# A change to a kernel

A Trainium2 kernel in raw Bass. Each change is traced through the code before it is run; then its result is given, and at the end why.

## The reference

~~~python
import numpy as np
import jax
import jax.numpy as jnp
def _softmax(x, axis=-1):
    return jax.nn.softmax(x, axis=axis)
def _gelu(x):
    return jax.nn.gelu(x, approximate=True)
def _silu(x):
    return jax.nn.silu(x)
def _sigmoid(x):
    return jax.nn.sigmoid(x)
def _layernorm(x, axis=-1, eps=1e-05):
    m = jnp.mean(x, axis=axis, keepdims=True)
    v = jnp.var(x, axis=axis, keepdims=True)
    return (x - m) / jnp.sqrt(v + eps)
def _scatter_add(tgt, idx, src, axis=0):
    return tgt.at[idx].add(src)
def _segment_sum(src, seg, n):
    return jax.ops.segment_sum(src, seg, n)
kernel_name = 'mk_prb_d1_jaxref_r8_5c60a5'
def setup_inputs(seed: int=0):
    np.random.seed(seed)
    _w = jnp.asarray
    def _L0_attn_setup():
        import jax, jax.numpy as jnp
        import numpy as np
        import math
        DIM = 128
        NUM_HEADS = 16
        HEAD_DIM = DIM // NUM_HEADS
        BATCH = 4
        SEQ = 512
        def _feature_map(x, R):
            x = x / math.sqrt(HEAD_DIM)
            proj = jnp.einsum('bhnd,dm->bhnm', x, R)
            sq_norm = jnp.sum(x * x, axis=-1, keepdims=True)
            return jnp.exp(proj - 0.5 * sq_norm)
        key = jax.random.key(seed)
        ks = jax.random.split(key, 10)
        s = 1.0 / math.sqrt(DIM)
        return {'x': jax.random.normal(ks[0], (BATCH, SEQ, DIM), dtype=jnp.float32), 'Wq': jax.random.normal(ks[1], (DIM, DIM), dtype=jnp.float32) * s, 'bq': jax.random.normal(ks[2], (DIM,), dtype=jnp.float32) * 0.01, 'Wk': jax.random.normal(ks[3], (DIM, DIM), dtype=jnp.float32) * s, 'bk': jax.random.normal(ks[4], (DIM,), dtype=jnp.float32) * 0.01, 'Wv': jax.random.normal(ks[5], (DIM, DIM), dtype=jnp.float32) * s, 'bv': jax.random.normal(ks[6], (DIM,), dtype=jnp.float32) * 0.01, 'Wo': jax.random.normal(ks[7], (DIM, DIM), dtype=jnp.float32) * s, 'bo': jax.random.normal(ks[8], (DIM,), dtype=jnp.float32) * 0.01, 'R': jax.random.normal(ks[9], (HEAD_DIM, HEAD_DIM), dtype=jnp.float32) * 0.4}
    _L0_attn_in = _L0_attn_setup()
    def _L0_ffn_setup():
        import jax, jax.numpy as jnp
        import numpy as np
        B, N, C, F, E, K = (2, 256, 128, 512, 8, 2)
        key = jax.random.key(seed)
        k = jax.random.split(key, 6)
        xavier1 = float(np.sqrt(6.0 / (C + F)))
        xavier2 = float(np.sqrt(6.0 / (F + C)))
        return {'x': jax.random.normal(k[0], (B, N, C), dtype=jnp.float32), 'router_w': jax.random.normal(k[1], (E, C), dtype=jnp.float32) * 0.01, 'w1': jax.random.uniform(k[2], (E, F, C), dtype=jnp.float32, minval=-xavier1, maxval=xavier1), 'b1': jnp.zeros((E, F), dtype=jnp.float32), 'w2': jax.random.uniform(k[3], (E, C, F), dtype=jnp.float32, minval=-xavier2, maxval=xavier2), 'b2': jnp.zeros((E, C), dtype=jnp.float32)}
    _L0_ffn_in = _L0_ffn_setup()
    _d = {'L0_attn_x': _L0_attn_in['x'], 'L0_attn_Wq': _L0_attn_in['Wq'], 'L0_attn_bq': _L0_attn_in['bq'], 'L0_attn_Wk': _L0_attn_in['Wk'], 'L0_attn_bk': _L0_attn_in['bk'], 'L0_attn_Wv': _L0_attn_in['Wv'], 'L0_attn_bv': _L0_attn_in['bv'], 'L0_attn_Wo': _L0_attn_in['Wo'], 'L0_attn_bo': _L0_attn_in['bo'], 'L0_attn_R': _L0_attn_in['R'], 'L0_ffn_router_w': _L0_ffn_in['router_w'], 'L0_ffn_w1': _L0_ffn_in['w1'], 'L0_ffn_b1': _L0_ffn_in['b1'], 'L0_ffn_w2': _L0_ffn_in['w2'], 'L0_ffn_b2': _L0_ffn_in['b2']}
    _x0 = _d['L0_attn_x']
    _d['L0_attn_x'] = jax.random.normal(jax.random.fold_in(jax.random.key(seed), 1), (16, 256, 128), dtype=_x0.dtype)
    del _x0
    return _d
def reference(L0_attn_x, L0_attn_Wq, L0_attn_bq, L0_attn_Wk, L0_attn_bk, L0_attn_Wv, L0_attn_bv, L0_attn_Wo, L0_attn_bo, L0_attn_R, L0_ffn_router_w, L0_ffn_w1, L0_ffn_b1, L0_ffn_w2, L0_ffn_b2):
    def _L0_attn_ref(x, Wq, bq, Wk, bk, Wv, bv, Wo, bo, R):
        import jax, jax.numpy as jnp
        import numpy as np
        import math
        DIM = 128
        NUM_HEADS = 16
        HEAD_DIM = DIM // NUM_HEADS
        BATCH = 4
        SEQ = 512
        def _feature_map(x, R):
            x = x / math.sqrt(HEAD_DIM)
            proj = jnp.einsum('bhnd,dm->bhnm', x, R)
            sq_norm = jnp.sum(x * x, axis=-1, keepdims=True)
            return jnp.exp(proj - 0.5 * sq_norm)
        b, n, _ = x.shape
        h, d = (NUM_HEADS, HEAD_DIM)
        def split_heads(t):
            return t.reshape(b, n, h, d).transpose(0, 2, 1, 3)
        q = split_heads(x @ Wq.T + bq)
        k = split_heads(x @ Wk.T + bk)
        v = split_heads(x @ Wv.T + bv)
        q_prime = _feature_map(q, R)
        k_prime = _feature_map(k, R)
        kv = jnp.einsum('bhnd,bhne->bhde', k_prime, v)
        z = 1.0 / (jnp.sum(q_prime, axis=-1) + 1e-08)
        out = jnp.einsum('bhnd,bhde,bhn->bhne', q_prime, kv, z)
        out = out.transpose(0, 2, 1, 3).reshape(b, n, DIM)
        return out @ Wo.T + bo
    def _L0_ffn_ref(x, router_w, w1, b1, w2, b2):
        import jax, jax.numpy as jnp
        import numpy as np
        B, N, C, F, E, K = (2, 256, 128, 512, 8, 2)
        Bb, Nn, Cc = x.shape
        x_flat = x.reshape(-1, Cc)
        logits = jnp.einsum('tc,ec->te', x_flat, router_w)
        probs = jax.nn.softmax(logits, axis=-1)
        top_w, top_idx = jax.lax.top_k(probs, K)
        top_w = top_w / (jnp.sum(top_w, axis=-1, keepdims=True) + 1e-09)
        h = jnp.einsum('tc,efc->tef', x_flat, w1) + b1[None]
        h = jax.nn.relu(h)
        y = jnp.einsum('tef,ecf->tec', h, w2) + b2[None]
        sel = jnp.take_along_axis(y, top_idx[:, :, None], axis=1)
        out = jnp.einsum('tkc,tk->tc', sel, top_w)
        return out.reshape(Bb, Nn, Cc)
    x = L0_attn_x
    xn = _layernorm(x, axis=-1)
    x = x + _L0_attn_ref(xn, L0_attn_Wq, L0_attn_bq, L0_attn_Wk, L0_attn_bk, L0_attn_Wv, L0_attn_bv, L0_attn_Wo, L0_attn_bo, L0_attn_R) + _L0_ffn_ref(xn, L0_ffn_router_w, L0_ffn_w1, L0_ffn_b1, L0_ffn_w2, L0_ffn_b2)
    return x
_drawn_inputs = setup_inputs
def setup_inputs(seed=0):
    import zlib
    import numpy as np
    out = dict(_drawn_inputs(seed))
    spreads = {'L0_ffn_b1': (0.0, 0.8), 'L0_ffn_b2': (0.0, 0.8)}
    factors = {'L0_attn_bq': 31.113, 'L0_attn_bk': 8.0, 'L0_attn_bo': 58.347}
    for name, (base, spread) in spreads.items():
        noise = np.random.default_rng([zlib.crc32(name.encode()), seed]).standard_normal(out[name].shape)
        drawn = base * np.exp(spread * noise) if base else spread * noise
        out[name] = jnp.asarray(drawn.astype(out[name].dtype))
    for name, factor in factors.items():
        out[name] = (out[name] * factor).astype(out[name].dtype)
    return out
~~~

## The kernel

This version passes the check below. Parts that the changes do not touch are left out, as marked.

~~~python
from contextlib import ExitStack
import concourse.bass as bass
from concourse import mybir
F32 = mybir.dt.float32
F16 = mybir.dt.float16
BF16 = mybir.dt.bfloat16
I32 = mybir.dt.int32
ALU = mybir.AluOpType
ACT = mybir.ActivationFunctionType
AX = mybir.AxisListType
ds = bass.ds
P = 128
C = 128
HEADS, HD = 16, 8
E, F = 8, 512
FC = F // P
WS = 16.0
RS = 1024.0
Q, K, V, PQ, PK = range(5)
def build(nc, x, wq, wk, wqT, wkT, wvT, woT, bq, bk, bv, bo, R, rwT, w1T, b1, w2T, b2, out):
    T = x.shape[0] * x.shape[1]
    NJ = T // P
    GT = 4
    GN = GT * P
    NG = NJ // GT
    NT = 2 * T // P + E
    PAIRS = 2 * T
    assert NT % 4 == 0 and x.shape[1] == 2 * P
    x_rows = x.rearrange("b n c -> (b n) c")
    out_rows = out.rearrange("b n c -> (b n) c")
    RW = 2 * C + 8
    slot_dram = nc.dram_tensor("slot_dram", [NT * P, RW], F16).ap()
    y_dram = nc.dram_tensor("y_dram", [PAIRS + 4 * P, C], F32).ap()
    with ExitStack() as ctx:
        def sb(name, shape, dt=F32):
            return ctx.enter_context(nc.sbuf_tensor(name, shape, dt))
        def sem(name):
            return ctx.enter_context(nc.semaphore(name))
        bank = [ctx.enter_context(nc.psum_tensor(f"bank{i}", [P, 512], F32)) for i in range(8)]
        xin = sb("xin", [P, NJ, C])
        xs = sb("xs", [P, NJ, RW], F16)
        xT = sb("xT", [P, 2, T], F16)
        xg = sb("xg", [P, NT, RW], F16)
        WSET = 4 * F + P + C
        wsets = sb("wsets", [P, E * WSET], F16)
        wv = wsets[:, :].rearrange("p (e n) -> p e n", e=E)
        w1h, w1l, w2h, w2l = (wv[:, :, i * F:(i + 1) * F] for i in range(4))
        b1_rows = wv[:, :, 4 * F:4 * F + P]
        b2_rows = wv[:, :, 4 * F + P:]
        wraw = sb("wraw", [P, E * F])
        wraw2 = sb("wraw2", [P, E * F])
        early = xg[:, :, :].rearrange("p t c -> p (t c)")
        b1_raw = early[:, 0:2048].bitcast(F32).rearrange("p (e f) -> p e f", e=E)
        b2_raw = early[:, 2048:4096].bitcast(F32).rearrange("p (e f) -> p e f", e=E)
        b1_hi = early[:, 4096:5120].rearrange("p (e f) -> p e f", e=E)
        b2_hi = early[:, 5120:6144].rearrange("p (e f) -> p e f", e=E)
        fill = early[:, 6144:6144 + 4 * RW].rearrange("p (u c) -> p u c", u=4)
        wnat = sb("wnat", [P, 2, C])
        w3 = sb("w3", [P, 3, C])
        wo_sb = sb("wo_sb", [P, C])
        WH = sb("WH", [P, 5, C], F16)
        WL = sb("WL", [P, 5, C], F16)
# ... lines 63 to 70 left out
        bo_bc = sb("bo_bc", [P, C])
        kb_rows = sb("kb_rows", [P, C], F16)
        kb_hi = sb("kb_hi", [P, C], F16)
        id16 = sb("id16", [P, P], F16)
        id32 = sb("id32", [P, P])
        ones16 = sb("ones16", [P, P], F16)
        onesb = sb("onesb", [P, P], BF16)
        before = sb("before", [P, P], BF16)
        blk = sb("blk", [P, HEADS, HD])
        negblk = sb("negblk", [P, C])
        chunk_of = sb("chunk_of", [P, FC, P], F16)
        rank8 = sb("rank8", [P, E])
        iota_t = sb("iota_t", [P, NT + 4])
        t_const = sb("t_const", [P, NJ], I32)
        ones_row = sb("ones_row", [P, E * NJ])
        HJ = NJ // 2
# ... lines 87 to 114 left out
        gate2 = sb("gate2", [P, NJ])
# ... lines 116 to 123 left out
        base = sb("base", [P, E])
# ... lines 125 to 138 left out
        NUM = C + HEADS
# ... lines 140 to 146 left out
        wset = [xs_free[:, i * WSET:(i + 1) * WSET] for i in range(3)] + [free2[:, 4096:4096 + WSET]]
        names = """consts rw_in wsmall_in biases_in w1_in w2_in filled
            stats sd_ready xn_ready hi_ready lo_ready xT_tr xT_ready
            rw_ready rblk_ready folded bpq_ready biases_split w_hi w_lo
            logits counts took_ready exp_in exp_out slots_known experts_known dve
            q_proj k_proj q_expo k_expo v_proj kv_sum nums o_trans wo_out
            q_sq k_sq q_feat k_feat v_ready kv_ready o_ready oT_ready acc_ready
            rows_landed slots_tr slots_ready set_ready h_ready hh_ready hl_ready y_ready y_out y_free
            summed stored""".split()
        S = {n: sem(n) for n in names}
        x_in = [sem(f"x_in{i}") for i in range(4)]
        place_in = [sem(f"place_in{i}") for i in range(4)]
        scatter_in = [sem(f"scatter_in{i}") for i in range(4)]
        rows_in = [sem(f"rows_in{i}") for i in range(NT // 8)]
        y_in = [sem(f"y_in{i}") for i in range(4)]
        block = ctx.enter_context(nc.Block())
        NW, NB = 7, 8
        XQ = NJ // 4
        at = {}
        @block.gpsimd
        def _(po):
            n = [0]
            def made(name, ins):
                ins.then_inc(S["consts"], 1)
                n[0] += 1
                at[name] = n[0]
                po.wait_ge(S["consts"], n[0])
            def select(name, t, op, basev, pattern, cm, fill_value):
                made(name, po.affine_select(out=t, in_=t, compare_op=op, fill=fill_value, base=basev, pattern=pattern,
                                            channel_multiplier=cm))
# ... lines 177 to 186 left out
            def low_parts(first, end):
                for g in range(first, end):
                    po.wait_ge(S["hi_ready"], g + 1)
                    tiles = slice(g * GT, (g + 1) * GT)
                    po.tensor_tensor(xs[:, tiles, C:2 * C], xn[:, g % (NG // 2), :, :], xs[:, tiles, 0:C],
                                     ALU.subtract).then_inc(S["lo_ready"], 1)
# ... lines 193 to 209 left out
            select("headof", kvm[:, :, C:], ALU.is_ge, HD - 1, [[0, 2], [HD, HEADS]], -1, 0.0)
            made("id32", po.memset(id32[:, :], 0.0))
            select("id32", id32[:, :], ALU.not_equal, 0, [[-1, P]], 1, 1.0)
            made("iota_t", po.iota(iota_t[:, :], [[1, NT + 4]], base=-2, channel_multiplier=0, **imp))
            made("b_rows", po.memset(b1_rows, 0.0))
            made("b_rows", po.memset(b2_rows, 0.0))
            made("chunk_of", po.memset(chunk_of[:, :, :], 0.0))
            select("chunk_of", chunk_of[:, :, :], ALU.not_equal, 0, [[-1, FC], [0, P]], 1, 1.0)
            select("chunk_of", chunk_of[:, :, :], ALU.not_equal, -32, [[-1, FC], [0, P]], 1, 1.0)
            made("t_const", po.iota(t_const[:, :], [[0, NJ]], base=T, channel_multiplier=0))
            po.wait_ge(S["filled"], 64)
            po.wait_ge(S["slots_known"], 1)
# ... lines 222 to 233 left out
            for t in range(NT):
                if t >= 4:
                    po.wait_ge(scatter_in[t % 4], t // 4 * 16)
                    po.sem_inc(S["y_free"], 1)
                po.wait_ge(S["y_out"], t + 1)
                po.indirect_dma_start(out=y_dram, out_offset=bass.IndirectOffsetOnAxis(ap=xg[:, t, 2 * C:2 * C + 2].bitcast(I32), axis=0),
                                      in_=yb[:, t % 4, :], in_offset=None).then_inc(scatter_in[t % 4], 16)
        @block.sync
        def _(sp):
            for i in range(4):
                sp.dma_start(xin[:, i * XQ:(i + 1) * XQ, :],
                             x_rows[i * XQ * P:(i + 1) * XQ * P].rearrange("(j p) c -> p j c", p=P)).then_inc(x_in[i], 16)
            for dst, src in ((bqk[:, 0:1], bq), (bqk[:, 1:2], bk), (bv_bc[:, :], bv.partition_broadcast(P)),
                             (bo_bc[:, :], bo.partition_broadcast(P)), (b1_raw[0:4, :, :], b1), (b1_raw[32:36, :, :], b1),
                             (b2_raw[0:1, :, :], b2), (b2_raw[32:33, :, :], b2)):
                sp.dma_start(dst, src).then_inc(S["biases_in"], 16)
            sp.dma_start(wraw[:, :], w1T).then_inc(S["w1_in"], 16)
            sp.dma_start(wraw2[:, :], w2T).then_inc(S["w2_in"], 16)
            sp.wait_ge(S["consts"], at["fill"])
            slots_v = slot_dram.rearrange("(r u p) c -> u p r c", u=4, p=P)
            for u in range(4):
                sp.dma_start(slots_v[u], fill[:, u, :].unsqueeze(1).to_broadcast([P, NT // 4, RW])).then_inc(S["filled"], 16)
            for u in range(4):
                sp.wait_ge(place_in[u], 16 * (2 * NJ // 4))
            sp.wait_ge(S["biases_split"], 1)
            for i in range(NT // 8):
                sp.dma_start(xg[:, i * 8:(i + 1) * 8, :],
                             slot_dram[i * 8 * P:(i + 1) * 8 * P].rearrange("(t p) c -> p t c", p=P)).then_inc(rows_in[i], 16)
            for i in range(NT // 8):
                sp.wait_ge(rows_in[i], 16)
                sp.sem_inc(S["rows_landed"], 8)
            for i in range(4):
                sp.wait_ge(scatter_in[i], 16 * (NT // 4))
            sp.wait_ge(S["w_lo"], 2 * NG)
            for i in range(4):
                for k, dst in ((0, wraw), (1, wraw2)):
                    rows = y_dram[k * T + i * XQ * P:k * T + (i + 1) * XQ * P]
                    sp.dma_start(dst[:, i * XQ * C:(i + 1) * XQ * C].rearrange("p (j c) -> p j c", c=C),
                                 rows.rearrange("(j p) c -> p j c", p=P)).then_inc(y_in[i], 16)
            for i in range(4):
                sp.wait_ge(S["summed"], (i + 1) * XQ)
                sp.dma_start(out_rows[i * XQ * P:(i + 1) * XQ * P].rearrange("(j p) c -> p j c", p=P),
                             xin[:, i * XQ:(i + 1) * XQ, :]).then_inc(S["stored"], 16)
            sp.wait_ge(S["stored"], 64)
        @block.scalar
        def _(ac):
            ac.dma_start(rw_raw[:, :], rwT).then_inc(S["rw_in"], 16)
            for dst, src in ((r_rep[:, :], R), (wnat[:, 0, :], wq), (wnat[:, 1, :], wk), (w3[:, 0, :], wqT),
                             (w3[:, 1, :], wkT), (w3[:, 2, :], wvT), (wo_sb[:, :], woT)):
                ac.dma_start(dst, src).then_inc(S["wsmall_in"], 16)
            def deviation(h):
                ac.wait_ge(S["stats"], h + 1)
                ac.activation(sd[:, :], veps[:, :], ACT.Sqrt).then_inc(S["sd_ready"], 1)
            def high(g):
                ac.wait_ge(S["xn_ready"], g + 1)
                b = g % (NG // 2)
                ac.activation(xs[:, ds(g * GT, GT), 0:C], xn[:, ds(b, 1), :, :].rearrange("p a j c -> p (a j) c"),
                              ACT.Copy).then_inc(S["hi_ready"], 1)
            def transposed(g, b):
                ac.wait_ge(S["xT_tr"], g + 1)
                ac.activation(xT[:, :, ds(g * GN, GN)],
                              bank[b][:, :].bitcast(F16).rearrange("p (s n) -> p s n", s=2), ACT.Copy).then_inc(S["xT_ready"], 1)
# ... lines 296 to 303 left out
            def weights_high(g):
                for i, raw in ((0, wraw), (2, wraw2)):
                    ac.activation(wsets[:, g * WSET + i * F:g * WSET + (i + 1) * F], raw[:, g * F:(g + 1) * F], ACT.Copy,
                                  scale=WS).then_inc(S["w_hi"], 1)
            def square(ready, g, dst, b, done):
                ac.wait_ge(ready, g + 1)
                ac.activation(dst, bank[0][:, :], ACT.Square, scale=1.0 / WS, bias=bqk[:, b:b + 1]).then_inc(done, 1)
            def features(g):
                ac.wait_ge(S["q_expo"], g + 1)
                ac.activation(qf[:, :], bank[1][:, :], ACT.Exp, scale=1.0 / WS, bias=bpq[:, 0:1]).then_inc(S["q_feat"], 1)
                ac.wait_ge(S["k_expo"], g + 1)
                ac.activation(kf[:, :, :].rearrange("p j c -> p (j c)"), bank[2][:, :], ACT.Exp, scale=1.0 / WS).then_inc(S["k_feat"], 1)
            def attended(g):
                ac.wait_ge(S["o_trans"], g + 1)
                ac.activation(oT[:, :], bank[7][:, :], ACT.Copy).then_inc(S["oT_ready"], 1)
            def squares(g):
                square(S["q_proj"], g, q2[:, :], 0, S["q_sq"])
                square(S["k_proj"], g, k2[:, :], 1, S["k_sq"])
# ... lines 322 to 333 left out
            ac.wait_ge(S["exp_in"], 2)
            ac.activation(ex[:, :, :], dlt[:, :, :], ACT.Exp, scale=1.0 / RS).then_inc(S["exp_out"], 1)
            ac.activation(ex2[:, :], d2[:, :], ACT.Exp, scale=1.0 / RS).then_inc(S["exp_out"], 1)
            def rows(t, b):
                ac.wait_ge(S["slots_tr"], t + 1)
                ac.activation(xgT[:, b, :, :].rearrange("p s c -> p (s c)"), bank[b][:, 0:P].bitcast(F16), ACT.Copy).then_inc(S["slots_ready"], 1)
            def hidden(t, b):
                ac.wait_ge(S["h_ready"], t + 1)
                ac.activation(hh[:, b, :], bank[2 + b][:, :], ACT.Relu).then_inc(S["hh_ready"], 1)
            def output(t, u, wait_free=True):
                ac.wait_ge(S["y_ready"], t + 1)
                if wait_free:
                    ac.wait_ge(S["y_free"], t - 3)
                ac.activation(yb[:, u, :], bank[4 + u % 2][:, 0:C], ACT.Copy, scale=1.0 / (WS * WS)).then_inc(S["y_out"], 1)
            rows(0, 0)
            rows(1, 1)
            hidden(0, 0)
            for t in range(4):
                rows(t + 2, t % 2)
                hidden(t + 1, (t + 1) % 2)
                output(t, t, wait_free=False)
            with ac.Fori(1, NT // 4 - 1) as r:
                for u in range(4):
                    rows(r * 4 + u + 2, u % 2)
                    hidden(r * 4 + u + 1, (u + 1) % 2)
                    output(r * 4 + u, u)
            for t in range(NT - 4, NT):
                if t + 2 < NT:
                    rows(t + 2, t % 2)
                if t + 1 < NT:
                    hidden(t + 1, (t + 1) % 2)
                output(t, t % 4)
        @block.vector
        def _(ve):
            n = [0]
            def step(ins):
                ins.then_inc(S["dve"], 1)
                n[0] += 1
                ve.wait_ge(S["dve"], n[0])
# ... lines 373 to 415 left out
            def first_max(src, m, pick, t0, t1):
                def over_e(a):
                    return a[:, t0:t1].unsqueeze(2).to_broadcast([P, t1 - t0, E])
                src, pick, eq_, sc_ = (a[:, t0:t1, :] for a in (src, pick, eq, sc))
                step(ve.tensor_reduce(m[:, t0:t1], src, AX.X, ALU.max))
                step(ve.tensor_tensor(eq_, src, over_e(m), ALU.is_equal))
                step(ve.tensor_tensor(sc_, eq_, rank8[:, :].unsqueeze(1).to_broadcast([P, t1 - t0, E]), ALU.mult))
                step(ve.tensor_reduce(mx[:, t0:t1], sc_, AX.X, ALU.max))
                step(ve.tensor_tensor(pick, sc_, over_e(mx), ALU.is_equal))
# ... lines 425 to 451 left out
            def values(g):
                ve.wait_ge(S["v_proj"], g + 1)
                ve.tensor_tensor(vv[:, :, :], bank[3][:, :].rearrange("p (j c) -> p j c", j=GT),
                                 bv_bc[:, :].unsqueeze(1).to_broadcast([P, GT, C]), ALU.add).then_inc(S["v_ready"], 1)
            def residual(g):
                ve.wait_ge(S["wo_out"], g + 1)
                ve.tensor_tensor(xin[:, ds(g * GT, GT), :], bank[7][:, :].rearrange("p (j c) -> p j c", j=GT),
                                 xin[:, ds(g * GT, GT), :], ALU.add).then_inc(S["acc_ready"], 1)
            def weights_low(g):
                ve.wait_ge(S["w_hi"], g * 2 + 2)
                for i, raw in ((0, wraw), (2, wraw2)):
                    hi, lo = (wsets[:, ds(g * WSET + (i + s) * F, F)] for s in range(2))
                    ve.scalar_tensor_tensor(lo, raw[:, ds(g * F, F)], WS, hi, ALU.mult, ALU.subtract).then_inc(S["w_lo"], 1)
            def key_values(g):
                ve.wait_ge(S["kv_sum"], g + 1)
                ve.scalar_tensor_tensor(kvm[:, :, 0:C], bank[4][:, 0:2 * C].rearrange("p (b c) -> p b c", b=2), 1.0 / WS,
                                        blk[:, :, :].rearrange("p h d -> p (h d)").unsqueeze(1).to_broadcast([P, 2, C]),
                                        ALU.mult, ALU.mult).then_inc(S["kv_ready"], 1)
# ... lines 470 to 482 left out
            def plus_bo(g):
                ve.tensor_tensor(xin[:, ds(g * GT, GT), :], xin[:, ds(g * GT, GT), :],
                                 bo_bc[:, :].unsqueeze(1).to_broadcast([P, GT, C]), ALU.add)
            def dve_group(g, first=False):
                values(g)
                if not first:
                    residual(g - 1)
                key_values(g)
                plus_bo(g)
                weigh(g)
                weights_low(g)
            dve_group(0, first=True)
            ve.wait_ge(S["consts"], at["b_rows"])
            for rows, raw, hi, n0, scale in ((b1_rows, b1_raw, b1_hi, FC, WS), (b2_rows, b2_raw, b2_hi, 1, WS * WS)):
                ve.tensor_scalar(rows[0:n0, :, :], raw[0:n0, :, :], scale, None, ALU.mult)
                step(ve.tensor_scalar(hi[32:32 + n0, :, :], raw[32:32 + n0, :, :], scale, None, ALU.mult))
                step(ve.scalar_tensor_tensor(rows[32:32 + n0, :, :], raw[32:32 + n0, :, :], scale,
                                             hi[32:32 + n0, :, :], ALU.mult, ALU.subtract))
            ve.sem_inc(S["biases_split"], 1)
            step(ve.tensor_tensor(cmp_t[:, :, :], end_t[:, :].unsqueeze(1).to_broadcast([P, NT + 4, E]),
                                  iota_t[:, :].unsqueeze(2).to_broadcast([P, NT + 4, E]), ALU.is_le))
            step(ve.tensor_reduce(et_f[:, :], cmp_t[:, :, :], AX.X, ALU.add))
            ve.tensor_scalar(et_i[:, :], et_f[:, :], float(E - 1), float(WSET), ALU.min, ALU.mult).then_inc(S["experts_known"], 1)
            ve.tensor_tensor(dlt[:, :, :], lg[:, :, :], m1[:, :].unsqueeze(2).to_broadcast([P, NJ, E]), ALU.subtract).then_inc(S["exp_in"], 1)
            ve.tensor_tensor(d2[:, :], m2[:, :], m1[:, :], ALU.subtract).then_inc(S["exp_in"], 1)
            with ve.Fori(1, NG) as g:
                dve_group(g)
            residual(NG - 1)
            regs = [ctx.enter_context(ve.register(f"set{i}")) for i in range(4)]
            def load_experts(r):
                ve.reg_load(regs, et_i[0:1, ds(r * 4, 4)])
                return [ve.snap(x, min_val=0, max_val=(E - 1) * WSET) for x in regs]
            def fetch_set(t, u, e, wait_used=True):
                if wait_used:
                    ve.wait_ge(S["y_ready"], t - 3)
                ve.tensor_copy(wset[u], wsets[:, ds(e, WSET)]).then_inc(S["set_ready"], 1)
            def low(t, b):
                ve.wait_ge(S["hh_ready"], t + 1)
                ve.scalar_tensor_tensor(hl[:, b, :], bank[2 + b][:, :], 0.0, hh[:, b, :], ALU.max, ALU.subtract).then_inc(S["hl_ready"], 1)
            def four_tiles(r, first=False):
                e = load_experts(r + 1)
                for u in range(4):
                    t = r * 4 + u
                    fetch_set(t + 2, (u + 2) % 4, e[u], wait_used=not (first and u < 2))
                    low(t + 1, (u + 1) % 2)
            ve.wait_ge(S["rows_landed"], 8)
            ve.wait_ge(S["experts_known"], 1)
            e = load_experts(0)
            fetch_set(0, 0, e[2], wait_used=False)
            fetch_set(1, 1, e[3], wait_used=False)
            low(0, 0)
            four_tiles(0, first=True)
            with ve.Fori(1, NT // 4 - 1) as r:
                four_tiles(r)
            e = load_experts(NT // 4)
            fetch_set(NT - 2, 2, e[0])
            low(NT - 3, 1)
            fetch_set(NT - 1, 3, e[1])
            low(NT - 2, 0)
            low(NT - 1, 1)
            ve.wait_ge(S["exp_out"], 2)
# ... lines 544 to 547 left out
            step(ve.reciprocal(rden[:, :], den[:, :]))
            ve.tensor_tensor(gate1[:, :], pr1[:, :], rden[:, :], ALU.mult)
            step(ve.tensor_tensor(gate2[:, :], pr2[:, :], rden[:, :], ALU.mult))
            for i in range(4):
                ve.wait_ge(y_in[i], 32)
                tiles = range(i * XQ, (i + 1) * XQ)
                for j in tiles:
                    ve.scalar_tensor_tensor(xin[:, j, :], wraw[:, j * C:(j + 1) * C], gate1[:, j:j + 1], xin[:, j, :], ALU.mult, ALU.add)
                ve.drain()
                for j in tiles:
                    last = ve.scalar_tensor_tensor(xin[:, j, :], wraw2[:, j * C:(j + 1) * C], gate2[:, j:j + 1], xin[:, j, :],
                                                   ALU.mult, ALU.add)
                last.then_inc(S["summed"], XQ)
        @block.tensor
        def _(pe):
            def mm(o, l, r, start=False, stop=False):
                return pe.matmul(o, l, r, start=start, stop=stop, skip_group_check=True)
            def transposes(g, b, first=False):
                pe.wait_ge(S["hi_ready"], g + 1)
                pe.wait_ge(S["lo_ready"], g + 1)
                if not first:
                    pe.wait_ge(S["xT_ready"], g - 1)
                o = bank[b][:, :].bitcast(F16)
                for s in range(2):
                    for j in range(GT):
                        to = (s * GT + j) * P
                        last = pe.transpose(o[:, to:to + P],
                                            xs[:, ds(g * GT + j, 1), s * C:(s + 1) * C].rearrange("p a c -> p (a c)"), id16[:, :])
                last.then_inc(S["xT_tr"], 1)
            def router(g):
                pe.wait_ge(S["xT_ready"], g + 1)
                for j in range(GT):
                    o = bank[7 if g < NG - 2 else 6][:, (g * GT + j) * E:(g * GT + j + 1) * E]
                    hi = xT[:, 0, ds(g * GN + j * P, P)]
                    mm(o, hi, rw[:, 0, :], start=(g in (0, NG - 2) and j == 0))
                    mm(o, hi, rw[:, 1, :])
                    last = mm(o, xT[:, 1, ds(g * GN + j * P, P)], rw[:, 0, :], stop=True)
                return last
# ... lines 586 to 600 left out
            def count_takers():
                pe.wait_ge(S["consts"], at["before"])
                pe.wait_ge(S["took_ready"], 2)
                flat = took[:, :, :].rearrange("p e j -> p (e j)")
                mm(bank[5][:, 0:E * NJ], before[:, :], flat, start=True, stop=True)
                mm(bank[6][:, 0:E * NJ], onesb[:, :], flat, start=True, stop=True).then_inc(S["counts"], 1)
            def project(g, w):
                for n_, (a, b) in enumerate(((WH, 0), (WH, 1), (WL, 0))):
                    m = mm(bank[0][:, :], a[:, w, :], xT[:, b, ds(g * GN, GN)], start=(n_ == 0), stop=(n_ == 2))
                return m
            def project_q(g, first=False):
                if not first:
                    pe.wait_ge(S["k_sq"], g)
                project(g, Q).then_inc(S["q_proj"], 1)
            def project_k(g):
                pe.wait_ge(S["q_sq"], g + 1)
                project(g, K).then_inc(S["k_proj"], 1)
# ... lines 618 to 640 left out
            def exponents_b(g):
                pe.wait_ge(S["q_sq"], g + 1)
                mm(bank[1][:, :], negblk[:, :], q2[:, :], stop=True).then_inc(S["q_expo"], 1)
                pe.wait_ge(S["k_sq"], g + 1)
                for j in range(GT):
                    m = mm(bank[2][:, j * P:(j + 1) * P], k2[:, j * P:(j + 1) * P], negblk[:, :], stop=True)
                m.then_inc(S["k_expo"], 1)
            def sums(g, first=False):
                pe.wait_ge(S["k_feat"], g + 1)
                pe.wait_ge(S["v_ready"], g + 1)
                if not first:
                    pe.wait_ge(S["kv_ready"], g)
                for b in range(2):
                    for s in range(2):
                        m = mm(bank[4][:, b * C:(b + 1) * C], kf[:, 2 * b + s, :], vv[:, 2 * b + s, :],
                               start=(b == 0 and s == 0), stop=(s == 1))
                m.then_inc(S["kv_sum"], 1)
            def numerators(g, first=False):
                pe.wait_ge(S["q_feat"], g + 1)
                pe.wait_ge(S["kv_ready"], g + 1)
                if not first:
                    pe.wait_ge(S["o_ready"], g)
                for a in range(GT):
                    m = mm(bank[5 + a // 2][:, a % 2 * NUM:(a % 2 + 1) * NUM], qf[:, a * P:(a + 1) * P], kvm[:, a // 2, :],
                           start=(a % 2 == 0), stop=True)
                m.then_inc(S["nums"], 1)
            def turn(g, first=False):
                pe.wait_ge(S["o_ready"], g + 1)
                if not first:
                    pe.wait_ge(S["acc_ready"], g)
                for a in range(GT):
                    m = pe.transpose(bank[7][:, a * P:(a + 1) * P], oo[:, a, :], id32[:, :])
                m.then_inc(S["o_trans"], 1)
            def project_out(g):
                pe.wait_ge(S["oT_ready"], g + 1)
                for a in range(GT):
                    m = mm(bank[7][:, a * P:(a + 1) * P], oT[:, a * P:(a + 1) * P], wo_sb[:, :], start=(a == 0), stop=True)
                m.then_inc(S["wo_out"], 1)
            def pe_group(g, last=False, turn_first=False):
                exponents_a(g)
                turn(g - 1, turn_first)
                exponents_b(g)
                if not last:
                    project_q(g + 1)
                project_out(g - 1)
                if not last:
                    project_k(g + 1)
                sums(g)
                numerators(g)
# ... lines 690 to 707 left out
            def slots(t, b, first=False):
                pe.wait_ge(S["rows_landed"], t + 1)
                if not first:
                    pe.wait_ge(S["slots_ready"], t - 1)
                o = bank[b][:, 0:P].bitcast(F16)
                for s in range(2):
                    m = pe.transpose(o[:, s * P:(s + 1) * P], xg[:, ds(t, 1), s * C:(s + 1) * C].rearrange("p a c -> p (a c)"), id16[:, :])
                m.then_inc(S["slots_tr"], 1)
            def layer1(t, u, first=False):
                b = u % 2
                pe.wait_ge(S["set_ready"], t + 1)
                pe.wait_ge(S["slots_ready"], t + 1)
                if not first:
                    pe.wait_ge(S["hl_ready"], t - 1)
                mm(bank[2 + b][:, :], wset[u][:, 4 * F:4 * F + P], chunk_of[:, :, :].rearrange("p f n -> p (f n)"), start=True)
                for c in range(FC):
                    o = bank[2 + b][:, c * P:(c + 1) * P]
                    h, l = (wset[u][:, s * F + c * P:s * F + (c + 1) * P] for s in range(2))
                    mm(o, h, xgT[:, b, 0, :])
                    mm(o, h, xgT[:, b, 1, :])
                    m = mm(o, l, xgT[:, b, 0, :], stop=(c == FC - 1))
                m.then_inc(S["h_ready"], 1)
            def layer2(t, u, first=False):
                b = u % 2
                w2h, w2l = (wset[u][:, s * F:(s + 1) * F] for s in (2, 3))
                if not first:
                    pe.wait_ge(S["y_out"], t - 1)
                o = bank[4 + b][:, 0:C]
                mm(o, ones16[:, :], wset[u][:, 4 * F + P:], start=True)
                pe.wait_ge(S["hh_ready"], t + 1)
                for c in range(FC):
                    mm(o, hh[:, b, c * P:(c + 1) * P], w2h[:, c * C:(c + 1) * C])
                    mm(o, hh[:, b, c * P:(c + 1) * P], w2l[:, c * C:(c + 1) * C])
                pe.wait_ge(S["hl_ready"], t + 1)
                for c in range(FC):
                    m = mm(o, hl[:, b, c * P:(c + 1) * P], w2h[:, c * C:(c + 1) * C], stop=(c == FC - 1))
                m.then_inc(S["y_ready"], 1)
            def four_tiles(r, first=False, last=False):
                for u in range(4):
                    t = r * 4 + u
                    if not (last and u >= 2):
                        slots(t + 2, u % 2)
                    if not (last and u == 3):
                        layer1(t + 1, (u + 1) % 4, first=(first and u == 0))
                    layer2(t, u, first=(first and u < 2))
            pe.wait_ge(S["consts"], at["chunk_of"])
            pe.wait_ge(S["acc_ready"], NG)
            slots(0, 0, first=True)
            slots(1, 1, first=True)
            layer1(0, 0, first=True)
            four_tiles(0, first=True)
            with pe.Fori(1, NT // 4 - 1) as r:
                four_tiles(r)
            four_tiles(NT // 4 - 1, last=True)
def kernel(L0_attn_x, L0_attn_Wq, L0_attn_bq, L0_attn_Wk, L0_attn_bk, L0_attn_Wv, L0_attn_bv, L0_attn_Wo, L0_attn_bo,
# ... lines 763 to 768 left out
    arrays = {
# ... lines 770 to 773 left out
        "R": np.tile(a(L0_attn_R), (HEADS, 1)),
        "rwT": a(L0_ffn_router_w).T,
        "w1T": w1.transpose(2, 0, 1).reshape(C, E * F),
        "b1": a(L0_ffn_b1).reshape(E, FC, P).transpose(1, 0, 2),
        "w2T": w2.reshape(E, C, FC, P).transpose(3, 0, 2, 1).reshape(P, E * FC * C),
        "b2": a(L0_ffn_b2)[None],
    }
    arrays = {f"in_{k}": np.ascontiguousarray(v) for k, v in arrays.items()}
    nc = bacc.Bacc("TRN2", target_bir_lowering=False, num_devices=1)
    args = [nc.dram_tensor(k, v.shape, mybir.dt.from_np(v.dtype), kind="ExternalInput").ap() for k, v in arrays.items()]
    result = nc.dram_tensor("out_0", (16, 256, 128), F32, kind="ExternalOutput").ap()
# ... lines 785 to 788 left out
~~~

## The check

Each version is built for the chip and then run in the instruction-level simulator with its race detector on. The run must end, and the outputs must be finite and agree with the reference within bounds. A version can fail by a data race, a semaphore race, a deadlock, NaN or inf, wrong values, a read of memory that it has not written, or a refusal by the build. The simulator fills memory that was never written with NaN and refuses most reads of bytes that still belong to an earlier tile.

## Change 1, to the kernel above

~~~diff
--- before.py
+++ after.py
@@ -41,18 +41,17 @@
         xs = sb("xs", [P, NJ, RW], F16)
         xT = sb("xT", [P, 2, T], F16)
         xg = sb("xg", [P, NT, RW], F16)
-        WSET = 4 * F + P + C
+        WSET = 4 * F + C + 2 * FC
         wsets = sb("wsets", [P, E * WSET], F16)
         wv = wsets[:, :].rearrange("p (e n) -> p e n", e=E)
         w1h, w1l, w2h, w2l = (wv[:, :, i * F:(i + 1) * F] for i in range(4))
-        b1_rows = wv[:, :, 4 * F:4 * F + P]
-        b2_rows = wv[:, :, 4 * F + P:]
+        b2_rows = wv[:, :, 4 * F:4 * F + C]
+        b1_cols = wsets[:, :].bitcast(F32).rearrange("p (e n) -> p e n", e=E)[:, :, WSET // 2 - FC:]
         wraw = sb("wraw", [P, E * F])
         wraw2 = sb("wraw2", [P, E * F])
         early = xg[:, :, :].rearrange("p t c -> p (t c)")
-        b1_raw = early[:, 0:2048].bitcast(F32).rearrange("p (e f) -> p e f", e=E)
+        b1_raw = early[:, 0:2 * E * FC].bitcast(F32).rearrange("p (e f) -> p e f", e=E)
         b2_raw = early[:, 2048:4096].bitcast(F32).rearrange("p (e f) -> p e f", e=E)
-        b1_hi = early[:, 4096:5120].rearrange("p (e f) -> p e f", e=E)
         b2_hi = early[:, 5120:6144].rearrange("p (e f) -> p e f", e=E)
         fill = early[:, 6144:6144 + 4 * RW].rearrange("p (u c) -> p u c", u=4)
         wnat = sb("wnat", [P, 2, C])
@@ -78,7 +77,6 @@
         before = sb("before", [P, P], BF16)
         blk = sb("blk", [P, HEADS, HD])
         negblk = sb("negblk", [P, C])
-        chunk_of = sb("chunk_of", [P, FC, P], F16)
         rank8 = sb("rank8", [P, E])
         iota_t = sb("iota_t", [P, NT + 4])
         t_const = sb("t_const", [P, NJ], I32)
@@ -151,16 +149,16 @@
             logits counts took_ready exp_in exp_out slots_known experts_known dve
             q_proj k_proj q_expo k_expo v_proj kv_sum nums o_trans wo_out
             q_sq k_sq q_feat k_feat v_ready kv_ready o_ready oT_ready acc_ready
-            rows_landed slots_tr slots_ready set_ready h_ready hh_ready hl_ready y_ready y_out y_free
-            summed stored""".split()
+            rows_landed slots_tr slots_ready set_ready banks_set seeded h_ready hh_ready hl_ready y_ready y_out y_free y2_gated
+            gates summed stored""".split()
         S = {n: sem(n) for n in names}
         x_in = [sem(f"x_in{i}") for i in range(4)]
         place_in = [sem(f"place_in{i}") for i in range(4)]
         scatter_in = [sem(f"scatter_in{i}") for i in range(4)]
         rows_in = [sem(f"rows_in{i}") for i in range(NT // 8)]
-        y_in = [sem(f"y_in{i}") for i in range(4)]
+        y_in = [sem(f"y_in{i}") for i in range(NG)]
         block = ctx.enter_context(nc.Block())
-        NW, NB = 7, 8
+        NW, NB = 7, 7
         XQ = NJ // 4
         at = {}
         @block.gpsimd
@@ -210,12 +208,8 @@
             select("headof", kvm[:, :, C:], ALU.is_ge, HD - 1, [[0, 2], [HD, HEADS]], -1, 0.0)
             made("id32", po.memset(id32[:, :], 0.0))
             select("id32", id32[:, :], ALU.not_equal, 0, [[-1, P]], 1, 1.0)
-            made("iota_t", po.iota(iota_t[:, :], [[1, NT + 4]], base=-2, channel_multiplier=0, **imp))
-            made("b_rows", po.memset(b1_rows, 0.0))
+            made("iota_t", po.iota(iota_t[:, :], [[1, NT + 4]], base=-1, channel_multiplier=0, **imp))
             made("b_rows", po.memset(b2_rows, 0.0))
-            made("chunk_of", po.memset(chunk_of[:, :, :], 0.0))
-            select("chunk_of", chunk_of[:, :, :], ALU.not_equal, 0, [[-1, FC], [0, P]], 1, 1.0)
-            select("chunk_of", chunk_of[:, :, :], ALU.not_equal, -32, [[-1, FC], [0, P]], 1, 1.0)
             made("t_const", po.iota(t_const[:, :], [[0, NJ]], base=T, channel_multiplier=0))
             po.wait_ge(S["filled"], 64)
             po.wait_ge(S["slots_known"], 1)
@@ -244,7 +238,7 @@
                 sp.dma_start(xin[:, i * XQ:(i + 1) * XQ, :],
                              x_rows[i * XQ * P:(i + 1) * XQ * P].rearrange("(j p) c -> p j c", p=P)).then_inc(x_in[i], 16)
             for dst, src in ((bqk[:, 0:1], bq), (bqk[:, 1:2], bk), (bv_bc[:, :], bv.partition_broadcast(P)),
-                             (bo_bc[:, :], bo.partition_broadcast(P)), (b1_raw[0:4, :, :], b1), (b1_raw[32:36, :, :], b1),
+                             (bo_bc[:, :], bo.partition_broadcast(P)), (b1_raw, b1),
                              (b2_raw[0:1, :, :], b2), (b2_raw[32:33, :, :], b2)):
                 sp.dma_start(dst, src).then_inc(S["biases_in"], 16)
             sp.dma_start(wraw[:, :], w1T).then_inc(S["w1_in"], 16)
@@ -265,16 +259,16 @@
             for i in range(4):
                 sp.wait_ge(scatter_in[i], 16 * (NT // 4))
             sp.wait_ge(S["w_lo"], 2 * NG)
-            for i in range(4):
+            for g in range(NG):
                 for k, dst in ((0, wraw), (1, wraw2)):
-                    rows = y_dram[k * T + i * XQ * P:k * T + (i + 1) * XQ * P]
-                    sp.dma_start(dst[:, i * XQ * C:(i + 1) * XQ * C].rearrange("p (j c) -> p j c", c=C),
-                                 rows.rearrange("(j p) c -> p j c", p=P)).then_inc(y_in[i], 16)
-            for i in range(4):
-                sp.wait_ge(S["summed"], (i + 1) * XQ)
-                sp.dma_start(out_rows[i * XQ * P:(i + 1) * XQ * P].rearrange("(j p) c -> p j c", p=P),
-                             xin[:, i * XQ:(i + 1) * XQ, :]).then_inc(S["stored"], 16)
-            sp.wait_ge(S["stored"], 64)
+                    rows = y_dram[k * T + g * GN:k * T + (g + 1) * GN]
+                    sp.dma_start(dst[:, g * GN:(g + 1) * GN].rearrange("p (j c) -> p j c", c=C),
+                                 rows.rearrange("(j p) c -> p j c", p=P)).then_inc(y_in[g], 16)
+            for g in range(NG):
+                sp.wait_ge(S["summed"], g + 1)
+                sp.dma_start(out_rows[g * GN:(g + 1) * GN].rearrange("(j p) c -> p j c", p=P),
+                             xin[:, g * GT:(g + 1) * GT, :]).then_inc(S["stored"], 16)
+            sp.wait_ge(S["stored"], 16 * NG)
         @block.scalar
         def _(ac):
             ac.dma_start(rw_raw[:, :], rwT).then_inc(S["rw_in"], 16)
@@ -337,6 +331,15 @@
             def rows(t, b):
                 ac.wait_ge(S["slots_tr"], t + 1)
                 ac.activation(xgT[:, b, :, :].rearrange("p s c -> p (s c)"), bank[b][:, 0:P].bitcast(F16), ACT.Copy).then_inc(S["slots_ready"], 1)
+            def seed(t, u, first=False):
+                ac.wait_ge(S["set_ready"], t + 1)
+                if first:
+                    ac.wait_ge(S["banks_set"], 1)
+                else:
+                    ac.wait_ge(S["hl_ready"], t - 1)
+                ac.activation(bank[2 + u % 2][:, :].rearrange("p (f n) -> p f n", f=FC),
+                              wset[u][:, WSET - 2 * FC:].bitcast(F32).unsqueeze(2).to_broadcast([P, FC, P]),
+                              ACT.Copy).then_inc(S["seeded"], 1)
             def hidden(t, b):
                 ac.wait_ge(S["h_ready"], t + 1)
                 ac.activation(hh[:, b, :], bank[2 + b][:, :], ACT.Relu).then_inc(S["hh_ready"], 1)
@@ -346,23 +349,34 @@
                     ac.wait_ge(S["y_free"], t - 3)
                 ac.activation(yb[:, u, :], bank[4 + u % 2][:, 0:C], ACT.Copy, scale=1.0 / (WS * WS)).then_inc(S["y_out"], 1)
             rows(0, 0)
+            seed(0, 0, first=True)
             rows(1, 1)
+            seed(1, 1, first=True)
             hidden(0, 0)
             for t in range(4):
+                seed(t + 2, (t + 2) % 4)
                 rows(t + 2, t % 2)
                 hidden(t + 1, (t + 1) % 2)
                 output(t, t, wait_free=False)
             with ac.Fori(1, NT // 4 - 1) as r:
                 for u in range(4):
+                    seed(r * 4 + u + 2, (u + 2) % 4)
                     rows(r * 4 + u + 2, u % 2)
                     hidden(r * 4 + u + 1, (u + 1) % 2)
                     output(r * 4 + u, u)
             for t in range(NT - 4, NT):
                 if t + 2 < NT:
+                    seed(t + 2, (t + 2) % 4)
                     rows(t + 2, t % 2)
                 if t + 1 < NT:
                     hidden(t + 1, (t + 1) % 2)
                 output(t, t % 4)
+            ac.wait_ge(S["gates"], 1)
+            for g in range(NG):
+                ac.wait_ge(y_in[g], 32)
+                for j in range(g * GT, (g + 1) * GT):
+                    last = ac.activation(wraw2[:, j * C:(j + 1) * C], wraw2[:, j * C:(j + 1) * C], ACT.Copy, scale=gate2[:, j:j + 1])
+                last.then_inc(S["y2_gated"], 1)
         @block.vector
         def _(ve):
             n = [0]
@@ -493,11 +507,11 @@
                 weights_low(g)
             dve_group(0, first=True)
             ve.wait_ge(S["consts"], at["b_rows"])
-            for rows, raw, hi, n0, scale in ((b1_rows, b1_raw, b1_hi, FC, WS), (b2_rows, b2_raw, b2_hi, 1, WS * WS)):
-                ve.tensor_scalar(rows[0:n0, :, :], raw[0:n0, :, :], scale, None, ALU.mult)
-                step(ve.tensor_scalar(hi[32:32 + n0, :, :], raw[32:32 + n0, :, :], scale, None, ALU.mult))
-                step(ve.scalar_tensor_tensor(rows[32:32 + n0, :, :], raw[32:32 + n0, :, :], scale,
-                                             hi[32:32 + n0, :, :], ALU.mult, ALU.subtract))
+            ve.tensor_scalar(b1_cols, b1_raw, WS, None, ALU.mult)
+            ve.tensor_scalar(b2_rows[0:1, :, :], b2_raw[0:1, :, :], WS * WS, None, ALU.mult)
+            step(ve.tensor_scalar(b2_hi[32:33, :, :], b2_raw[32:33, :, :], WS * WS, None, ALU.mult))
+            step(ve.scalar_tensor_tensor(b2_rows[32:33, :, :], b2_raw[32:33, :, :], WS * WS, b2_hi[32:33, :, :],
+                                         ALU.mult, ALU.subtract))
             ve.sem_inc(S["biases_split"], 1)
             step(ve.tensor_tensor(cmp_t[:, :, :], end_t[:, :].unsqueeze(1).to_broadcast([P, NT + 4, E]),
                                   iota_t[:, :].unsqueeze(2).to_broadcast([P, NT + 4, E]), ALU.is_le))
@@ -523,21 +537,20 @@
                 e = load_experts(r + 1)
                 for u in range(4):
                     t = r * 4 + u
-                    fetch_set(t + 2, (u + 2) % 4, e[u], wait_used=not (first and u < 2))
                     low(t + 1, (u + 1) % 2)
+                    fetch_set(t + 3, (u + 3) % 4, e[u], wait_used=not (first and u == 0))
             ve.wait_ge(S["rows_landed"], 8)
             ve.wait_ge(S["experts_known"], 1)
             e = load_experts(0)
-            fetch_set(0, 0, e[2], wait_used=False)
-            fetch_set(1, 1, e[3], wait_used=False)
+            for t in range(3):
+                fetch_set(t, t, e[t + 1], wait_used=False)
             low(0, 0)
             four_tiles(0, first=True)
             with ve.Fori(1, NT // 4 - 1) as r:
                 four_tiles(r)
             e = load_experts(NT // 4)
-            fetch_set(NT - 2, 2, e[0])
             low(NT - 3, 1)
-            fetch_set(NT - 1, 3, e[1])
+            fetch_set(NT - 1, 3, e[0])
             low(NT - 2, 0)
             low(NT - 1, 1)
             ve.wait_ge(S["exp_out"], 2)
@@ -548,16 +561,16 @@
             step(ve.reciprocal(rden[:, :], den[:, :]))
             ve.tensor_tensor(gate1[:, :], pr1[:, :], rden[:, :], ALU.mult)
             step(ve.tensor_tensor(gate2[:, :], pr2[:, :], rden[:, :], ALU.mult))
-            for i in range(4):
-                ve.wait_ge(y_in[i], 32)
-                tiles = range(i * XQ, (i + 1) * XQ)
-                for j in tiles:
+            ve.sem_inc(S["gates"], 1)
+            for g in range(NG):
+                ve.wait_ge(y_in[g], 32)
+                for j in range(g * GT, (g + 1) * GT):
                     ve.scalar_tensor_tensor(xin[:, j, :], wraw[:, j * C:(j + 1) * C], gate1[:, j:j + 1], xin[:, j, :], ALU.mult, ALU.add)
                 ve.drain()
-                for j in tiles:
-                    last = ve.scalar_tensor_tensor(xin[:, j, :], wraw2[:, j * C:(j + 1) * C], gate2[:, j:j + 1], xin[:, j, :],
-                                                   ALU.mult, ALU.add)
-                last.then_inc(S["summed"], XQ)
+                ve.wait_ge(S["y2_gated"], g + 1)
+                tiles = slice(g * GT, (g + 1) * GT)
+                ve.tensor_tensor(xin[:, tiles, :], xin[:, tiles, :], wraw2[:, g * GN:(g + 1) * GN].rearrange("p (j c) -> p j c", c=C),
+                                 ALU.add).then_inc(S["summed"], 1)
         @block.tensor
         def _(pe):
             def mm(o, l, r, start=False, stop=False):
@@ -713,13 +726,10 @@
                 for s in range(2):
                     m = pe.transpose(o[:, s * P:(s + 1) * P], xg[:, ds(t, 1), s * C:(s + 1) * C].rearrange("p a c -> p (a c)"), id16[:, :])
                 m.then_inc(S["slots_tr"], 1)
-            def layer1(t, u, first=False):
+            def layer1(t, u):
                 b = u % 2
-                pe.wait_ge(S["set_ready"], t + 1)
                 pe.wait_ge(S["slots_ready"], t + 1)
-                if not first:
-                    pe.wait_ge(S["hl_ready"], t - 1)
-                mm(bank[2 + b][:, :], wset[u][:, 4 * F:4 * F + P], chunk_of[:, :, :].rearrange("p f n -> p (f n)"), start=True)
+                pe.wait_ge(S["seeded"], t + 1)
                 for c in range(FC):
                     o = bank[2 + b][:, c * P:(c + 1) * P]
                     h, l = (wset[u][:, s * F + c * P:s * F + (c + 1) * P] for s in range(2))
@@ -733,7 +743,7 @@
                 if not first:
                     pe.wait_ge(S["y_out"], t - 1)
                 o = bank[4 + b][:, 0:C]
-                mm(o, ones16[:, :], wset[u][:, 4 * F + P:], start=True)
+                mm(o, ones16[:, :], wset[u][:, 4 * F:4 * F + C], start=True)
                 pe.wait_ge(S["hh_ready"], t + 1)
                 for c in range(FC):
                     mm(o, hh[:, b, c * P:(c + 1) * P], w2h[:, c * C:(c + 1) * C])
@@ -748,13 +758,15 @@
                     if not (last and u >= 2):
                         slots(t + 2, u % 2)
                     if not (last and u == 3):
-                        layer1(t + 1, (u + 1) % 4, first=(first and u == 0))
+                        layer1(t + 1, (u + 1) % 4)
                     layer2(t, u, first=(first and u < 2))
-            pe.wait_ge(S["consts"], at["chunk_of"])
             pe.wait_ge(S["acc_ready"], NG)
+            for b in range(2):
+                m = mm(bank[2 + b][:, :], id16[:, :], xT[:, 0, 0:GN], start=True, stop=True)
+            m.then_inc(S["banks_set"], 1)
             slots(0, 0, first=True)
             slots(1, 1, first=True)
-            layer1(0, 0, first=True)
+            layer1(0, 0)
             four_tiles(0, first=True)
             with pe.Fori(1, NT // 4 - 1) as r:
                 four_tiles(r)
@@ -774,7 +786,7 @@
         "R": np.tile(a(L0_attn_R), (HEADS, 1)),
         "rwT": a(L0_ffn_router_w).T,
         "w1T": w1.transpose(2, 0, 1).reshape(C, E * F),
-        "b1": a(L0_ffn_b1).reshape(E, FC, P).transpose(1, 0, 2),
+        "b1": a(L0_ffn_b1).reshape(E, FC, P).transpose(2, 0, 1),
         "w2T": w2.reshape(E, C, FC, P).transpose(3, 0, 2, 1).reshape(P, E * FC * C),
         "b2": a(L0_ffn_b2)[None],
     }
~~~

### Trace

1. The diff, in order.
 - `WSET` becomes 2048+128+8 = 2184. `b2_rows` moves to 2048..2175; `b1_cols` is an F32 view of halves 2176..2183. `b1_hi` goes and `b1_raw` shrinks to 64 halves.
 - `chunk_of` goes.
 - New semaphores: `banks_set`, `seeded`, `y2_gated`, `gates`; `y_in` grows to 8; `NB` is 7.
 - GpSimd: `iota_t` base -1; the memset of `b1_rows` and the `chunk_of` selects go.
 - Sync: one `b1` load; final loads and stores per group of four tiles.
 - ScalarE: `seed` writes banks 2 and 3; a new tail scales `wraw2` by `gate2`.
 - VectorE: new bias preparation, fetch distance 3, new final sum.
 - TensorE: `layer1` waits on `seeded`; two setup matmuls into banks 2 and 3; the wait for `chunk_of` goes.
 - Host: `b1` transposed as (2,0,1).

2. Constants: T=4096, NJ=32, NG=8, GN=512, NT=72. As F32 a set is 1092 words, and `[:, :, WSET // 2 - FC:]` is words 1088..1091, halves 2176..2183. This is disjoint from the weights (0..2047) and from b2. Set starts are multiples of 4368 bytes, so F32 alignment holds. `wset[3]` starts at half 4096 of `free2`, its bias at 6272, also even.

3. Bias layout. The host array is [P, E, FC]; `b1_raw` has 32 words, viewed [P,8,4]: shapes agree. Element (p,e,f) is b1[e, 128f+p]. The stationary chunk c of `layer1` puts hidden unit 128c+p on partition p of columns c*128.., with tokens along the columns. `seed` writes word f over 128 columns of chunk f. The scale WS matches weights scaled by WS. Values are right.

4. DMA counts. `biases_in` had 8 loads; now bq, bk, bv, bo, b1 and two b2 loads make 7, equal to `NB`. The unseen waits using `NB` stay consistent if they multiply it by 16. `b1_raw` is read before `biases_split`, and the following `step` calls wait for later VectorE completions, so Sync's row loads into `xg` follow the reads.

5. Expert index. With base -1, entry i describes tile i-1. The prologue uses e[1..3] for tiles 0..2. `load_experts(r + 1)` holds entries 4r+4..4r+7, i.e. tiles 4r+3..4r+6, matching `t + 3`. First trip: tiles 3..6; r=9: 39..42; r=16: 67..70. Then `load_experts(18)` reads entries 72..75 of 76, and e[0] is tile 71. All 72 tiles are fetched once, in order.

6. Is a weight slot overwritten early? `fetch_set(t + 3, ...)` waits `y_ready >= t`, so tile t-1, the last user of slot (t+3)%4, has finished layer 2. Its seed read is earlier still, since `layer1` waited on `seeded`. For t=0, slot 3 is new. Slot 2 is now filled before `low(0, 0)`. Its bytes are in `xs_free`, whose defining line is left out. `rows_landed >= 8` follows every `place_in` wait, so if this is `xs`, the placement reads are over; its transposes preceded attention. Nothing printed contradicts this.

7. Will adding onto a ScalarE seed work? The Trainium skill's PSUM page says ScalarE writes leave `has_written` alone and a matmul without `first_mm` adds where the bit is set. The two matmuls with `start=True` cover 512 columns and M=128, setting every bit in banks 2 and 3. `layer1` has no start afterwards, transposes go to banks 0 and 1, layer 2 to banks 4 and 5. Bits remain set over all 72 tiles. The setup products are overwritten by `seed`. They follow `acc_ready >= 8`, hence the last reads of banks 2 and 3 by `k_feat` and `v_ready`. `banks_set` hangs on the second matmul, and matmuls complete in order.

8. Bank collisions. `seed(t)` waits `hl_ready >= t-1`, so tile t-2's matmuls, Relu and VectorE read of that bank are complete. `layer1(t)` waits `seeded >= t+1`. For t=2 the wait is 1, for t=40 it is 39, for t=71 it is 70. Tiles 0 and 1 wait `banks_set`. The removed waits on `set_ready` and `hl_ready` both come through `seeded`.

9. Deadlock? At trip t ScalarE's `seed(t+2)` needs `set_ready >= t+3` and `hl_ready >= t+1`. The latter comes from `low(t)`, fed by the previous trip's `hidden(t)`. VectorE then runs `fetch_set(t+2)`, needing only `y_ready >= t-1`, i.e. layer 2 of tile t-2. TensorE's layer 2 of t-2 precedes `slots(t+1)`; none needs the pending seed. At the start, seeds 0 and 1 need the first two prologue fetches. At the end, seed 71 sits in trip 69 and needs fetch 71, behind `low(69)`, whose `hidden(69)` is in trip 68. No cycle appears.

10. Removed wait for `chunk_of`. Does it expose `ones16`? Its creation is left out. `slots` waits `rows_landed`, which follows `biases_split`, which follows VectorE's wait for `at["b_rows"]`; a memset before that count is covered. `id16` was already used by `transposes`. `xT` at columns 0..511 was used by the projections; if `free2` aliases it, the printed writes there (tile 3's set, later buffers) come after `slots_tr` or `hh_ready`, both behind the setup matmuls.

11. Bits through an F16 copy. `fetch_set` copies the set, F32 bias words included, as fp16. High halves of values near 16*b1 have ordinary fp16 exponents. Low halves are arbitrary: about one in 32 has exponent 31 and looks like fp16 NaN or inf. If quieted, bit 9 of a 23-bit mantissa changes, a relative 2^-14; flushed subnormals lose less. Values survive if payload is kept. Canonicalisation of payload would alter only the low half, below 2^-7 relative. Whether the simulator objects to a NaN-looking fp16 element in a copy is not settled by the printed lines; the Trainium skill does not say. This stays an open risk.

12. Tail. `gates` rises after a `step` that waits for gate2, following gate1. ScalarE waits `gates` and `y_in[g] >= 32` (two loads), scales four tiles in place, then signals. VectorE adds gate1 parts, drains, waits `y2_gated >= g+1`, and adds 512 columns. Group 0 is columns 0..511, group 3 1536..2047, group 7 3584..4095, inside 4096. Sync waits `summed >= g+1` and finally `stored` 128. A per-partition scale is an ordinary operand of the activation. The loads follow `w_lo >= 16`, so the raw weights are consumed.

13. Weighing. Indices, slots, banks and waits all close. The riskiest new access is the addition onto the seeded banks, closed by the `start=True` matmuls before `banks_set`. The residual doubt is the F16 copy of F32 words, which would show as NaN on the way. The forecast is a pass.

Verdict before the run: it passes the check (chance of passing: 66 in 100).

### Result

The version produced NaN or inf.

~~~text
NonfiniteError: wsets has 21 nan elements, 0.007512019230769231%
~~~

## Trying a fix

Step 11's open risk is the fault: 21 of 279,552 elements, 128 × 2184, is 0.007512 percent, one `fetch_set` source in `wsets`. Bias words read as F16 halves look like NaN. The copy must read F32 words, with `et_i` offsets counted in words.

~~~diff
--- before.py
+++ after.py
@@ -517,5 +517,5 @@
                                   iota_t[:, :].unsqueeze(2).to_broadcast([P, NT + 4, E]), ALU.is_le))
             step(ve.tensor_reduce(et_f[:, :], cmp_t[:, :, :], AX.X, ALU.add))
-            ve.tensor_scalar(et_i[:, :], et_f[:, :], float(E - 1), float(WSET), ALU.min, ALU.mult).then_inc(S["experts_known"], 1)
+            ve.tensor_scalar(et_i[:, :], et_f[:, :], float(E - 1), float(WSET // 2), ALU.min, ALU.mult).then_inc(S["experts_known"], 1)
             ve.tensor_tensor(dlt[:, :, :], lg[:, :, :], m1[:, :].unsqueeze(2).to_broadcast([P, NJ, E]), ALU.subtract).then_inc(S["exp_in"], 1)
             ve.tensor_tensor(d2[:, :], m2[:, :], m1[:, :], ALU.subtract).then_inc(S["exp_in"], 1)
@@ -526,9 +526,9 @@
             def load_experts(r):
                 ve.reg_load(regs, et_i[0:1, ds(r * 4, 4)])
-                return [ve.snap(x, min_val=0, max_val=(E - 1) * WSET) for x in regs]
+                return [ve.snap(x, min_val=0, max_val=(E - 1) * (WSET // 2)) for x in regs]
             def fetch_set(t, u, e, wait_used=True):
                 if wait_used:
                     ve.wait_ge(S["y_ready"], t - 3)
-                ve.tensor_copy(wset[u], wsets[:, ds(e, WSET)]).then_inc(S["set_ready"], 1)
+                ve.tensor_copy(wset[u].bitcast(F32), wsets[:, :].bitcast(F32)[:, ds(e, WSET // 2)]).then_inc(S["set_ready"], 1)
             def low(t, b):
                 ve.wait_ge(S["hh_ready"], t + 1)
~~~

A pair of finite F16 values cannot form an F32 NaN, because the high half would need exponent 31, and the bias words are finite F32. Sets are 1092 words; the last offset, 7644, ends exactly at 8736. Semaphore counts stay. The risks are a runtime slice of a bitcast view, a left-out user of `et_i`, and pairs that form F32 subnormals, should the copy flush them. A later fault could still show, but steps 5 to 9 hold. Chance of passing: 86 in 100.

The patched version passed the check.

The pass confirms that the F32 copy carries a whole set closely enough for the check's bounds and that offsets in words select the same experts. It does not show how a copy treats F32 subnormals (not run on a chip). The patch cures the fault, adds no wait and gives up nothing of the change. "The copy must read F32 words" is too strong for the whole set: a separate F32 copy of the last eight halves, beside an F16 copy of the rest, would also do.

## Why change 1 failed

The deciding rule is that a NaN-looking operand element fails this check even in a plain copy; it comes from the message. Before the change the set held only genuine fp16 values, so `ve.tensor_copy(wset[u], wsets[:, ds(e, WSET)])` read it under its own type. Whatever a chip does to such elements would change only the low half of a bias word, under 2^-7 of the bias, so harm there is unclear.

The trace in hindsight. Step 11 reached the place and the odds, and it named the deciding question as an "open risk", but most of it weighed accuracy after the copy. The false step is 13: it called the addition onto the seeded banks "the riskiest new access", kept the copy as "residual doubt" and forecast a pass, which holds only if a copy's operand is not tested.

Multiplying out step 11's own figure would have shown the size: 512 low halves per set, one in 32, is about 16 in each fetch. A NaN-looking operand was then practically certain, and only the checker's treatment of it was left to decide.

Step 11 also says "flushed subnormals lose less" than 2^-14. A subnormal low half reaches 1023, which is almost 2^-13 of the mantissa, so the loss can be greater.

Steps 5 to 9, on which the rest of the tile loop turns, hold, and the patched version passed with their waits unchanged.

To carry over. When fp32 words are packed into a buffer that is later copied whole under an fp16 type, count the halves that would read as exponent 31, and treat NaN in the copy's operand as a failure of this check. Ask as well whether the type used for the copy carries every bit pattern unchanged.
